# A change to a kernel

A Trainium2 kernel in raw Bass. Each change is traced through the code before it is run; then its result is given, and at the end why.

## The inputs

From the reference program:

~~~python
kernel_name = 'mk_pixart_resid_d4_seqx_r8_c10e00'
~~~

The reference program's inputs, by name, type and shape:

~~~text
x: float32 [64, 64, 128]
ctx_1024: float32 [64, 64, 128]
condB_tau: float32 [64]
fside_BxS2_0: float32 [64, 64]
condB_pt: float32 [64]
_lenS2: int32 [64]
L0_xcond_Wq: float32 [128, 128]
L0_xcond_bq: float32 [128]
L0_xcond_Wk: float32 [128, 128]
L0_xcond_bk: float32 [128]
L0_xcond_Wv: float32 [128, 128]
L0_xcond_bv: float32 [128]
L0_xcond_Wo: float32 [128, 128]
L0_xcond_bo: float32 [128]
L0_ffn_g_info: float32 [12, 2, 128]
L0_ffn_W_qkv: float32 [128, 384]
L0_ffn_W_proj: float32 [128, 128]
L0_ffn_b_proj: float32 [128]
L1_xcond_Wq: float32 [128, 128]
L1_xcond_bq: float32 [128]
L1_xcond_Wk: float32 [128, 128]
L1_xcond_bk: float32 [128]
L1_xcond_Wv: float32 [128, 128]
L1_xcond_bv: float32 [128]
L1_xcond_Wo: float32 [128, 128]
L1_xcond_bo: float32 [128]
L1_ffn_Wg: float32 [128, 8]
L1_ffn_We: float32 [128, 128]
L1_ffn_be: float32 [128]
L2_xcond_W_a: float32 [128, 128]
L2_xcond_W_c: float32 [128, 256]
L2_ffn_gate_w: float32 [128, 8]
L2_ffn_sh_gate: float32 [128, 256]
L2_ffn_sh_up: float32 [128, 256]
L2_ffn_sh_down: float32 [256, 128]
L2_ffn_rt_gate: float32 [8, 128, 256]
L2_ffn_rt_up: float32 [8, 128, 256]
L2_ffn_rt_down: float32 [8, 256, 128]
L3_xcond_Wq: float32 [128, 128]
L3_xcond_bq: float32 [128]
L3_xcond_Wk: float32 [128, 128]
L3_xcond_bk: float32 [128]
L3_xcond_Wv: float32 [128, 128]
L3_xcond_bv: float32 [128]
L3_xcond_Wo: float32 [128, 128]
L3_xcond_bo: float32 [128]
L3_ffn_Wr: float32 [8, 128]
L3_ffn_br: float32 [8]
L3_ffn_W1: float32 [8, 512, 128]
L3_ffn_b1: float32 [8, 512]
L3_ffn_W2: float32 [8, 128, 512]
L3_ffn_b2: float32 [8, 128]
~~~

## The kernel

This version passes the check below. Parts that the changes do not touch are left out, as marked.

~~~python
from contextlib import ExitStack
import numpy as np
import concourse.bass as bass
from concourse import mybir
from concourse.alu_op_type import AluOpType as ALU
ACT = mybir.ActivationFunctionType
AX = mybir.AxisListType
F32 = mybir.dt.float32
BF16 = mybir.dt.bfloat16
I32 = mybir.dt.int32
U32 = mybir.dt.uint32
B, S, D = 64, 64, 128
H, E = 16, 8
G = H // 2
TOK = B * S
TILES = TOK // 128
CHUNK = 512
CHUNKS = TOK // CHUNK
# ... lines 19 to 28 left out
UNIT = 4
UNITS = B // UNIT
RG = 4
HPR = H // RG
CST = [("ident", 128), ("v_mask", 16), ("add_left", 128), ("head4", HPR), ("heads_pad", 48),
       ("heads_rep", 128), ("mean_h", 8), ("first_w", NE), ("not_first", 256), ("upto", 128), ("below", 128),
       ("not_first8", 64), ("region", 64), ("idx_row", 64),
       ("idx_col", 1), ("half_f", 128), ("slot_no", SLOTS), ("row_no", TILES), ("spare_row", SLOTS)]
CST_AT = {}
CST_COLS = 0
# ... lines 39 to 41 left out
def constants():
# ... lines 43 to 46 left out
    parts = {
# ... lines 48 to 55 left out
        "not_first": np.tile(np.arange(TILES) > 0, NE)[None, :] + 0 * p[:, None],
# ... lines 57 to 64 left out
        "row_no": 128 * (SLOTS + np.arange(TILES))[None, :] + p[:, None],
        "spare_row": 128 * np.arange(SLOTS)[None, :] + p[:, None],
    }
    return np.concatenate([parts[n] for n, _ in CST], axis=1).astype(np.float32)
# ... lines 69 to 83 left out
def build(nc, a, out):
    ctx = ExitStack()
    with ctx:
# ... lines 87 to 90 left out
        def sem(name):
            return ctx.enter_context(nc.semaphore(name))
        X = sb("X", [128, TILES, D])
        ctxT = sb("ctxT", [128, TOK])
        QT = sb("QT", [128, TILES * (D + 2)])
        ROW = [D + 2, D + 1]
        rows_of_x = [QT[:, 0:TILES * w].rearrange("p (t d) -> p t d", d=w) for w in ROW]
# ... lines 98 to 101 left out
        cst = sb("cst", [128, CST_COLS])
        def const(name, rows=128):
            return cst[0:rows, CST_AT[name]:CST_AT[name] + dict(CST)[name]]
# ... lines 105 to 133 left out
        stats = sb("stats", [128, TILES, 6])
        lnw = sb("lnw", [128, 6, TILES])
        rstd = sb("rstd", [128, TILES])
        nmr = sb("nmr", [128, TILES])
# ... lines 138 to 151 left out
        rt = sb("rt", [128, 4, NE, TILES])
# ... lines 153 to 158 left out
        logit = sb("logit", [128, NE, TILES])
        oh = sb("oh", [128, NE, TILES])
# ... lines 161 to 173 left out
        gate = sb("gate", [128, 4, TILES])
# ... lines 175 to 177 left out
        be = sb("be", [128, D])
# ... lines 179 to 185 left out
        gcols = sb("gcols", [128, 2, TILES])
# ... lines 187 to 194 left out
        dest = sb("dest", [128, TILES], U32)
# ... lines 196 to 214 left out
        XS_ROWS = NE * TOK + (SLOTS - TILES) * 128
# ... lines 216 to 221 left out
        psS = [ps_sc[:, 512 * i:512 * i + 512] for i in range(2)]
        psP = [ps_sc[:, 1024 + 512 * i:1536 + 512 * i] for i in range(2)]
        psO = [ps_pt[:, 512 * i:512 * i + 512] for i in range(2)]
# ... lines 225 to 248 left out
        q_ready = sem("q_ready")
        k_ready = sem("k_ready")
# ... lines 251 to 255 left out
        bo_ready = sem("bo_ready")
        scores_ready = sem("scores_ready")
        max_ready = sem("max_ready")
        shifted = sem("shifted")
# ... lines 260 to 291 left out
        a_ready = sem("a_ready")
# ... lines 293 to 309 left out
        group_scan = sem("group_scan")
        group_rank = sem("group_rank")
        placed = sem("placed")
# ... lines 313 to 318 stand in the diff
        rows_back = [sem(f"rows_back{i}") for i in range(4)]
        numbered = sem("numbered")
        row_nos = sem("row_nos")
# ... lines 322 to 342 left out
        GROUPS = CHUNKS // 2
        GROUP_STEPS = 7
        by_group = lambda x: x[:, :, :].rearrange("p e t -> p (e t)").rearrange("p (q e t) -> p q e t", q=GROUPS, e=NE)
# ... lines 346 to 367 left out
        reg_masked = sem("reg_masked")
        reg_kept = sem("reg_kept")
        REG_STEPS = B // 4
        UPD_OF = [0, 1, 2, 6]
        units_before = [UNITS * l for l in range(5)]
# ... lines 373 to 381 left out
        def _(sp):
            sp.dma_start(ctxT[:, 0:1024], a["ctxT"][:, 0:1024]).then_inc(ctx_first, 16)
            sp.dma_start(cst[:, :], a["cst"]).then_inc(cst_loaded, 16)
# ... lines 385 to 404 left out
            for h in range(2):
                sp.dma_start(gcols[64 * h:64 * h + 64, 0, :], a["pt2"][h:h + 1, :].broadcast_to([64, TILES])).then_inc(l2_loaded, 16)
# ... lines 407 to 409 left out
            def zero_rows(m):
                sp.wait_ge(zero_ready, 1)
                zeros = slots[:, :, :].rearrange("p s e -> p (s e)")[:, 0:2 * ROW[m]]
                n = XS_ROWS // 256
                sp.dma_start(xs_dram[m].rearrange("(t p r) d -> p t (r d)", p=128, r=2),
                             zeros.unsqueeze(1).broadcast_to([128, n, 2 * ROW[m]])).then_inc(zeroed, 16)
# ... lines 416 to 420 left out
                        at = 32 * r + 3 * h + j
                        sp.dma_start(delta_r[at:at + 1, :].rearrange("o (p k) -> o p k", k=S),
                                     dlb[32 * h:32 * h + 32, j, :]).then_inc(rows_moved, 16)
# ... lines 424 to 430 stand in the diff
                for h in range(3):
                    src = clsb[:, h // 2, :].rearrange("c (p h k) -> c p h k", h=2, k=S)[:, :, h % 2, :]
                    sp.dma_start(class_r[32 * r + h:32 * r + h + 1, :].rearrange("o (c p k) -> o c p k", c=CHUNKS, k=S),
                                 src).then_inc(class_moved, 16)
# ... lines 435 to 441 stand in the diff
                sp.dma_start(maskR[j:j + 1, :].rearrange("o (t j k) -> o t j k", j=2, k=S)[:, :, j, :],
                             wmaskb_by_tile[j]).then_inc(win_rows, 16)
            sp.wait_ge(scores_ready, units_before[3])
            sp.dma_start(QT[:, 0:TOK].rearrange("p (t d) -> p t d", d=D),
                         a["ctx_1024"].rearrange("b s d -> (b s) d").rearrange("(t p) d -> p t d", p=128)).then_inc(ctx2_loaded, 16)
            def mixture(m):
# ... lines 448 to 474 left out
                sp.wait_ge(scattered, 16 * TILES * (m + 1))
# ... lines 476 to 493 left out
            for q in range(4):
                sp.wait_ge(x_updated, TILES * 7 + 8 * q + 8)
# ... lines 496 to 498 left out
        def _(pool):
# ... lines 500 to 508 left out
                pool.wait_ge(consts_ready, 3 + 2 * i)
                pool.memset(v_groups[rows, :, 1 - i, :], 0.0).then_inc(consts_ready, 1)
                pool.memset(v_groups[rows, :, i, E], 1.0).then_inc(consts_ready, 1)
            pool.wait_ge(consts_ready, 7)
# ... lines 513 to 523 stand in the diff
                        pool.tensor_tensor(
# ... lines 525 to 533 stand in the diff
                    pool.wait_ge(q_ready, CHUNKS + c + 1)
                    q = QT[:, CHUNK * c:CHUNK * c + CHUNK]
                    pool.tensor_tensor(sq[c], q, q, ALU.mult).then_inc(squared, 1)
# ... lines 537 to 544 left out
            def registers():
# ... lines 546 to 562 left out
                unrolled(REG_STEPS, 1, step)
            attention(0)
            classes()
            registers()
            attention(1)
            attention(2)
# ... lines 569 to 573 left out
            pool.tensor_tensor(rows, rows, gcols[:, 1, :].unsqueeze(2).broadcast_to([128, TILES, D]), ALU.mult).then_inc(gauss_ready, 1)
            def keep_xt(k, turn, u, live):
                wait_reuse(pool, c_in_psum, k - 1)
                pool.wait_ge(xt_ready, CHUNKS * 4 + k + 1)
                pool.sem_inc(slot_free, 1)
                pool.tensor_copy(xt2[u], xts[u][:, :]).then_inc(x2_copied, 1)
            pipeline(pool, CHUNKS, 2, 0, keep_xt)
            def mixture(m):
# ... lines 582 to 589 left out
                for q in range(GROUPS):
                    pool.wait_ge(placed, GROUPS * m + q + 1)
                    if m == 0:
                        pool.wait_ge(scored, 2 * q + 2)
# ... lines 594 to 599 stand in the diff
                    pool.wait_ge(e_y, before + k + 1)
                    pool.sem_inc(slot_free, 1)
                    pool.indirect_dma_start(ys_dram[:, :], bass.IndirectOffsetOnAxis(to_row[u // 4][:, u % 4:u % 4 + 1], 0),
# ... lines 603 to 614 left out
            attention(3)
            mixture(1)
        @block.vector
        def _(v):
# ... lines 619 to 634 left out
            def windows():
                v.wait_ge(cst_loaded, CST_DMAS * 16)
                v.wait_ge(l2_loaded, 80)
                v.tensor_scalar(winb[:, 2:3], winb[:, 0:1], -WINDOW, 0.0, ALU.add, ALU.max).then_inc(win_step, 1)
                v.tensor_scalar(winb[:, 3:4], winb[:, 0:1], WINDOW, None, ALU.add).then_inc(win_step, 1)
                v.tensor_copy(winb[:, 1:2], leni[:, :]).then_inc(win_step, 1)
                v.wait_ge(win_step, 3)
                v.tensor_tensor(winb[:, 3:4], winb[:, 3:4], winb[:, 1:2], ALU.min).then_inc(win_step, 1)
                v.tensor_scalar(wmask[:, 0, :], idx_row[0:64, :], winb[:, 2:3], -BIG, ALU.is_lt, ALU.mult).then_inc(win_step, 1)
                v.wait_ge(win_step, 5)
                v.tensor_scalar(wmask[:, 1, :], idx_row[0:64, :], winb[:, 3:4], -BIG, ALU.is_gt, ALU.mult).then_inc(win_step, 1)
                v.wait_ge(win_step, 6)
                v.tensor_tensor(wmaskb[:, :], wmask[:, 0, :], wmask[:, 1, :], ALU.min).then_inc(win_step, 1)
                v.tensor_scalar(gcols[:, 1, :], gcols[:, 0, :], idx_col, None, ALU.subtract).then_inc(gcol_step, 1)
                v.wait_ge(gcol_step, 1)
                v.tensor_tensor(gcols[:, 1, :], gcols[:, 1, :], gcols[:, 1, :], ALU.mult).then_inc(gcol_step, 1)
            def guides():
                v.wait_ge(g_loaded, 16)
                v.tensor_scalar(guide_pad, heads_pad, gcol[:, 0:1], None, ALU.mult).then_inc(sim_step, 1)
                v.tensor_tensor(gcol[:, 1:2], gcol[:, 0:1], gcol[:, 0:1], ALU.mult).then_inc(sim_step, 1)
            def tile_stats(ln, t):
                if ln == 0:
                    v.wait_ge(x_loaded, 64)
                else:
                    v.wait_ge(x_updated, TILES * (ln - 1) + t + 1)
                v.bn_stats(stats[:, bass.ds(t, 1), :].rearrange("p o c -> p (o c)"),
                           X[:, bass.ds(t, 1), :].rearrange("p o d -> p (o d)")).then_inc(stats_ready, 1)
            def norms(l):
                nonlocal n_ln
                v.wait_ge(stats_ready, TILES * (l + 1))
# ... lines 665 to 697 left out
            def take_values(l, c, slot):
                v.wait_ge(v_proj, CHUNKS * l + c + 1)
                v.tensor_copy(v_groups[0:64, bass.ds(c * CHUNKS * G, CHUNKS * G), 0, 0:E],
                              psO[slot][0:64, :].rearrange("p (g d) -> p g d", d=E)).then_inc(v_ready, 1)
# ... lines 702 to 710 left out
            def prepare(l, ln, tau):
                def step(k, turn, u, live):
# ... lines 713 to 718 left out
                    if live(2):
# ... lines 720 to 722 left out
                        v.scalar_tensor_tensor(
                            QT[:, bass.ds(c * CHUNK, CHUNK)].rearrange("p (b s) -> p b s", b=BPC),
                            psS[r][:, :].rearrange("p (b s) -> p b s", b=BPC), bqkv[:, l, 0:1],
                            tau[:, bass.ds(c * BPC, BPC)].unsqueeze(2).broadcast_to([128, BPC, S]),
                            ALU.add, ALU.mult).then_inc(q_ready, 1)
# ... lines 728 to 730 left out
            def attention(l):
                wb = units_before[l]
                masked = l == 1
                def scores(u):
                    n = wb + u
# ... lines 736 to 741 left out
                    if masked and u >= 2:
                        mix_registers(u - 2)
                    wait_reuse(v, p_turned, 4 * (n - 1))
                    for t in range(2):
                        g = slice(HPR * t, HPR * t + HPR)
                        v.wait_ge(max_ready, 2 * n + t + 1)
                        v.tensor_tensor(pr[:, t], sc[:, :, g], mx4[:, :, g].unsqueeze(3).broadcast_to([128, RG, HPR, S]),
                                        ALU.subtract).then_inc(shifted, 1)
                def values(u):
                    n = wb + u
# ... lines 752 to 758 left out
                def mix_registers(u):
                    of_reg = ots[:, :].rearrange("p (b s) -> p b s", s=S)[:, :, 0:REG]
                    v.wait_ge(o_evac, wb + u + 1)
                    v.scalar_tensor_tensor(of_reg, of_reg, 0.5, reg_out[:, UNIT * u:UNIT * u + UNIT, :],
                                           ALU.mult, ALU.add).then_inc(ots_mixed, 1)
                def update(u):
                    n = wb + u
                    t = 2 * u
                    v.wait_ge(y_ready, n + 1)
                    v.wait_ge(bo_added, TILES * l + t + 2)
                    xt = X[:, t:t + 2, :]
                    v.tensor_tensor(xt, psY[:, 0:256].rearrange("p (t d) -> p t d", d=D), xt, ALU.add).then_inc(x_updated, 2)
                def finish_registers():
                    v.wait_ge(reg_kept, REG_STEPS)
# ... lines 773 to 775 left out
                                    reg_all[:, :, 1, :], ALU.mult).then_inc(reg_ready, 1)
                    v.wait_ge(reg_ready, 1)
                for u in range(UNITS + 3):
                    if u < UNITS:
# ... lines 780 to 785 stand in the diff
                        values(u - 1)
                    if 2 <= u <= UNITS + 1:
                        update(u - 2)
# ... lines 789 to 791 left out
            def classes():
# ... lines 793 to 796 left out
                v.tensor_scalar(n2[0][:, :], psS[0][:, :], n2g[:, 0:1], None, ALU.mult).then_inc(sim_act, 1)
# ... lines 798 to 805 left out
                v.tensor_tensor(y, psS[1][:, :], y, ALU.mult).then_inc(sim_newton, 1)
# ... lines 807 to 827 left out
            def registers():
                kept = [xts[i][:, 0:8 * REG_ROWS] for i in range(2)]
                def step(k, turn, u, live):
                    s = u
                    if live(0):
                        sc = psS[s][:, 0:4 * S].rearrange("p (b s) -> p b s", b=4)
# ... lines 834 to 841 left out
                    if live(2):
# ... lines 843 to 845 left out
                        v.tensor_tensor(kept[s].rearrange(by_head, i=HPR, q=REG), psO[s][:, 0:8 * REG_ROWS].rearrange(by_head, i=HPR, q=REG),
                                        head4.unsqueeze(1).unsqueeze(3).broadcast_to([128, 8, HPR, REG]),
                                        ALU.mult).then_inc(reg_masked, 1)
                        v.wait_ge(reg_masked, k - 1)
                        v.tensor_reduce(reg_all[:, k - 2].rearrange("p j (b q) -> p (j b) q", q=REG),
                                        kept[s].rearrange("p (x i q) -> p x q i", i=HPR, q=REG), AX.X, ALU.add).then_inc(reg_kept, 1)
                unrolled(REG_STEPS, 2, step)
            def prepare_own():
                def step(k, turn, u, live):
# ... lines 855 to 857 left out
                    if live(1):
                        r = (u + 1) % 2
                        v.wait_ge(q_proj, CHUNKS + k)
                        v.tensor_scalar(QT[:, bass.ds((k - 1) * CHUNK, CHUNK)], psS[r][:, :], bqkv[:, 1, 0:1],
                                        float(E) ** -0.5, ALU.add, ALU.mult).then_inc(q_ready, 1)
                pipeline(v, CHUNKS, 2, 1, step)
            keys(0)
            v.wait_ge(w_loaded, W_DMAS * 16)
            v.wait_ge(bias_through, 1)
            v.tensor_tensor(bo[:, :, :].rearrange("p l d -> p (l d)"), psY[:, :],
# ... lines 868 to 875 stand in the diff
            classes()
            registers()
            attention(1)
# ... lines 879 to 881 left out
            attention(2)
# ... lines 883 to 885 left out
            def routing():
                n = 0
                by_tile = lambda x: x.rearrange("p e t -> p t e")
                best = lambda j: gate[:, j, :].unsqueeze(1).broadcast_to([128, NE, TILES])
# ... lines 890 to 894 left out
                v.scalar_tensor_tensor(rt[:, 1, :, :], rt[:, 0, :, :], 0.0, first_w.unsqueeze(2).broadcast_to([128, NE, TILES]),
# ... lines 896 to 901 left out
                v.tensor_copy(rt[:, 2, :, :], psO[0][:, 0:256].rearrange("p (e t) -> p e t", e=NE)).then_inc(route_step, 1)
# ... lines 903 to 908 left out
                v.tensor_tensor(flat(3), flat(3), psO[1][:, 0:256], ALU.add).then_inc(route_step, 1)
                v.wait_ge(route_step, n + 9)
            def mixture1():
                norms(3)
                def step(k, turn, u, live):
# ... lines 914 to 917 left out
                    if live(2):
                        r = u
                        v.wait_ge(route_pe, k - 1)
                        for h, ps in enumerate((psS[r], psO[r])):
# ... lines 922 to 950 left out
            def attention2():
                norms(4)
                def step(k, turn, u, live):
                    s, r = u, (u + 1) % 2
                    if live(1):
                        v.wait_ge(s2_ready, k)
                        wait_reuse(v, e2_ready, TPC * (k - 2))
                        v.tensor_reduce(nmx[r][:, :], psS[0][:, :].rearrange("p (t l) -> p t l", l=128), AX.X, ALU.max,
                                        negate=True).then_inc(nmx_ready, 1)
                    if live(0):
# ... lines 961 to 964 left out
                        v.tensor_copy(KT[:, bass.ds(k * CHUNK, CHUNK)], psP[0][:, :]).then_inc(a_ready, 1)
# ... lines 966 to 972 left out
                    if live(2):
# ... lines 974 to 978 left out
                        v.tensor_tensor(cx[s][:, :].rearrange("p (t d) -> p t d", d=D),
                                        psO[0][:, :].rearrange("p (t d) -> p t d", d=D),
# ... lines 981 to 983 left out
            def mixture(m):
# ... lines 985 to 990 left out
                def best_of(q):
                    n = GROUP_STEPS * (GROUPS * m + q)
# ... lines 993 to 1009 left out
                def place(q):
                    n = GROUP_STEPS * (GROUPS * m + q)
# ... lines 1012 to 1015 left out
                    v.wait_ge(group_rank, GROUPS * m + q + 1)
                    v.tensor_tensor(at[:, q], psP[q % 2][:, 0:64].rearrange("p (e t) -> p e t", e=NE), one[:, q],
# ... lines 1018 to 1024 left out
                    v.tensor_copy(dest[:, ts], gate[:, 1, ts]).then_inc(placed, 1)
                def step(k, turn, u, live):
# ... lines 1027 to 1031 left out
                    if live(2):
                        c = k - 2
                        v.wait_ge(route_pe, CHUNKS * (m + 1) + c + 1)
                        src = psO[c % 2][:, 0:NE * TPC].rearrange("p (t e) -> p e t", e=NE)
# ... lines 1036 to 1052 left out
                done(v.tensor_scalar(ei[:, 0, :], psO[0][:, 0:NE], 127.0, None, ALU.add))
# ... lines 1054 to 1075 left out
                def shared_step(k, turn, u, live):
                    if live(0):
                        for j in range(2):
# ... lines 1079 to 1081 left out
                            v.tensor_tensor(sh_h[u][j][:, :], sc2[j][:, :], psP[j][:, :], ALU.mult).then_inc(sh_hid, 1)
                    if live(1):
                        v.wait_ge(sh_out, k)
                        xc = X[:, bass.ds((k - 1) * TPC, TPC), :].rearrange("p t d -> p (t d)")
                        v.tensor_tensor(xc, psO[(u + 1) % 2][:, :], xc, ALU.add).then_inc(sh_added, 1)
                if m == 0:
                    pipeline(v, CHUNKS, 2, 1, shared_step)
                def expert_step(k, turn, u, live):
# ... lines 1090 to 1099 left out
                    if live(1):
                        r = (s + 1) % 2
                        if m == 0:
# ... lines 1103 to 1105 left out
                            v.scalar_tensor_tensor(hb[r][:, 0:F], psS[r][:, F:2 * F], score, act2[r][:, 0:F],
                                                   ALU.mult, ALU.mult).then_inc(e_h, 1)
                    if live(2):
                        v.wait_ge(e_hturned, before + k - 1)
                        wait_reuse(v, e_out, before + k - 3)
                        v.tensor_copy(hT[s][:, 0:F], psP[s][:, 0:F]).then_inc(e_hT, 1)
# ... lines 1112 to 1130 left out
            attention(3)
            mixture(1)
        @block.scalar
        def _(act):
# ... lines 1135 to 1148 left out
            def take_keys(l, c, slot):
                act.wait_ge(k_proj, CHUNKS * l + c + 1)
                act.activation(KT[:, bass.ds(c * CHUNK, CHUNK)], psP[slot][:, :], ACT.Identity,
                               bias=bqkv[:, l, 1:2]).then_inc(k_ready, 1)
            def take_upper_values(l, c, slot):
                act.wait_ge(v_proj, CHUNKS * l + c + 1)
                act.activation(v_groups[64:128, bass.ds(c * CHUNKS * G, CHUNKS * G), 1, 0:E],
                               psO[slot][64:128, :].rearrange("p (g d) -> p g d", d=E), ACT.Copy).then_inc(v_upper, 1)
# ... lines 1157 to 1163 left out
            def take_own(c):
# ... lines 1165 to 1168 left out
                act.activation(v_groups[0:64, c * CHUNKS * G:c * CHUNKS * G + CHUNKS * G, 0, 0:E],
                               psO[slot][0:64, :].rearrange("p (g d) -> p g d", d=E), ACT.Copy).then_inc(v_ready, 1)
            def attention(l):
                wb = units_before[l]
                def exponentials(u):
                    for t in range(2):
                        half_p = P_s[u % 2][:, 1024 * t:1024 * t + 1024]
                        act.wait_ge(shifted, 2 * (wb + u) + t + 1)
                        act.activation(half_p, half_p, ACT.Exp).then_inc(exp_ready, 1)
                def take_outputs(u):
                    n = wb + u
                    act.wait_ge(o_turned, n + 1)
                    wait_reuse(act, y_ready, n)
                    act.activation(ots[:, :], psY[:, 256:512], ACT.Copy).then_inc(o_evac, 1)
                def turned(u):
                    n = wb + u
                    wait_reuse(act, pv_ready, n)
                    for c in range(4):
                        act.wait_ge(p_turned, 4 * n + c + 1)
                        act.activation(P_t[:, 512 * c:512 * c + 512], ps_pt[:, 512 * (c % 2):512 * (c % 2) + 512],
                                       ACT.Copy).then_inc(p_evac, 1)
                for u in range(UNITS + 2):
                    if u >= 2:
                        take_outputs(u - 2)
                    if 1 <= u <= UNITS:
                        turned(u - 1)
                    if u < UNITS:
                        exponentials(u)
# ... lines 1197 to 1202 left out
            def registers():
                def step(k, turn, u, live):
                    s, r = u, (u + 1) % 2
                    if live(1):
                        act.wait_ge(reg_turned, k)
                        wait_reuse(act, reg_pv, k - 2)
                        act.activation(Pt[r][:, 0:4 * RG * REG_ROWS].rearrange("p (g q) -> p g q", q=REG_ROWS),
                                       psP[r].rearrange("p (g q) -> p g q", q=32)[:, :, 0:REG_ROWS], ACT.Copy).then_inc(reg_evac, 1)
# ... lines 1211 to 1216 left out
                unrolled(REG_STEPS, 1, step)
                act.wait_ge(reg_pv, REG_STEPS)
            act.wait_ge(w0_loaded, 32)
# ... lines 1220 to 1228 stand in the diff
            registers()
            attention(1)
            rstds(2)
            keys(2)
            prepare(2)
            attention(2)
# ... lines 1235 to 1248 left out
            def attention2():
                rstds(4)
                def step(k, turn, u, live):
                    s, r = u, (u + 1) % 2
                    if live(4):
                        act.wait_ge(cx_turned, k - 3)
                        wait_reuse(act, c_in_psum, k - 5)
                        act.activation(cxT[s][:, :], psP[1][:, :], ACT.Copy).then_inc(cxT_ready, 1)
                    if live(3):
                        act.wait_ge(at_turned, k - 2)
                        wait_reuse(act, cx_in_psum, k - 4)
                        act.activation(at2[r][:, :], psO[1][:, :], ACT.Copy).then_inc(at_ready, 1)
                    if live(2):
# ... lines 1262 to 1264 left out
                        for t in range(TPC):
                            act.activation(sc2[s][:, 128 * t:128 * t + 128], psS[0][:, 128 * t:128 * t + 128], ACT.Exp,
# ... lines 1267 to 1269 left out
                    if live(4):
                        act.wait_ge(c_in_psum, k - 3)
                        wait_reuse(act, x_updated, TILES * 4 + TPC * (k - 5))
                        act.activation(th[s][:, :], psS[1][:, :], ACT.Tanh).then_inc(th_ready, 1)
                pipeline(act, CHUNKS, 2, 4, step)
            mixture1()
            def mixture(m):
# ... lines 1277 to 1292 left out
                if m == 0:
                    def shared_step(k, turn, u, live):
                        for j in range(2):
                            act.wait_ge(sh_gate, 2 * k + j + 1)
                            wait_reuse(act, sh_hid, 2 * k + j - 1)
                            act.activation(sc2[j][:, :], psS[j][:, :], ACT.Silu).then_inc(sh_act, 1)
                    pipeline(act, CHUNKS, 2, 0, shared_step)
                def expert_step(k, turn, u, live):
                    s = u % 2
                    if live(1):
                        r = (s + 1) % 2
                        act.wait_ge(e_hidden, before + k)
                        if m == 0:
                            wait_reuse(act, e_h, before + k - 2)
                            score = by_row(xl[(u + 7) % 8 // 4], m)[:, (u + 3) % 4, D + 1:D + 2]
                            act.activation(act2[r][:, 0:F], psS[r][:, 0:F], ACT.Silu, scale=score).then_inc(e_act, 1)
                        else:
                            wait_reuse(act, e_hturned, before + k - 2)
                            act.activation(hb[r][:, 0:F], psS[r][:, 0:F], ACT.Relu).then_inc(e_h, 1)
                    if live(3):
# ... lines 1313 to 1316 left out
                        act.activation(ys[us // 4][:, 128 * (us % 4):128 * (us % 4) + 128], psO[(s + 1) % 2][:, 0:128],
# ... lines 1318 to 1325 left out
            prepare(6)
            attention(3)
            mixture(1)
# ... lines 1329 to 1334 stand in the diff
                    pe.wait_ge(xn_half, TPC // 2 * (CHUNKS * SHARED_LN.index(ln) + k + 1))
            def project_kv(l, c, src, slot):
                w = W[l]
                wait_reuse(pe, k_ready, CHUNKS * l + c - 1)
                pe.matmul(psP[slot][:, :], w[:, 1, :], src, start=True, stop=True).then_inc(k_proj, 1)
                wait_reuse(pe, v_ready, CHUNKS * l + c - 1)
                wait_reuse(pe, v_upper, CHUNKS * l + c - 1)
                for b in range(BPC):
                    for i in range(2):
                        mm = pe.matmul(psO[slot][64 * i:64 * i + 64, 64 * b:64 * b + 64], src[:, S * b:S * b + S],
# ... lines 1345 to 1352 left out
            def prepare(l, ln, kept=None):
                w = W[l]
                def step(k, turn, u, live):
# ... lines 1356 to 1362 left out
                    if live(1):
# ... lines 1364 to 1366 left out
                        wait_reuse(pe, q_ready, CHUNKS * l + k - 2)
                        x_t = xts[r][:, :] if kept is None else kept[:, bass.ds(c * CHUNK, CHUNK)]
                        pe.matmul(psS[r][:, :], w[:, 0, :], x_t, start=True, stop=True).then_inc(q_proj, 1)
                pipeline(pe, CHUNKS, 2, 1, step)
            def attention(l):
                wb = units_before[l]
                masked = l == 1
# ... lines 1374 to 1376 left out
                pe.wait_ge(q_ready, CHUNKS * (l + 1))
                if masked:
                    pe.wait_ge(class_moved, 16 * CLASS_ROWS)
                    pe.wait_ge(reg_shifted, REG_STEPS)
                    pe.wait_ge(reg_evac, REG_STEPS)
                def scores(u):
                    n = wb + u
                    pe.wait_ge(staged, 2 * (n + 1))
                    wait_reuse(pe, shifted, 2 * n)
                    for r in range(RG):
                        rows = slice(32 * r, 32 * r + (3 if masked else 6))
                        row = (class_r if masked else delta_r)[rows, 2 * S * u:2 * S * u + 2 * S]
                        row = row.rearrange("o (p k) -> o p k", k=S).unsqueeze(2)
                        bank = ps_sc[:, 512 * r:512 * r + 512].rearrange("p (t i k) -> p t i k", t=2, i=HPR)
                        if masked:
                            for t in range(2):
                                pe.matmul(bank[:, t], class_l[rows, 128 * (2 * u + t):128 * (2 * u + t) + 128],
                                          row[:, t].broadcast_to([3, HPR, S]), start=(t == 0), stop=False, skip_group_check=True)
                        else:
                            pe.matmul(bank, add_l[rows, :], row.broadcast_to([6, 2, HPR, S]), start=True, stop=False,
# ... lines 1397 to 1403 left out
                                               QT[rows, at:at + S], keys_by_head[u % 2][rows, 2 * t + b, :, :],
                                               start=False, stop=(t == 1), skip_group_check=True)
                    mm.then_inc(scores_ready, 1)
# ... lines 1407 to 1414 stand in the diff
                        mm = pe.transpose(ps_pt[:, 512 * (c % 2) + 128 * r:512 * (c % 2) + 128 * r + 128],
                                          P_s[u % 2][:, at:at + 128], ident)
                    mm.then_inc(p_turned, 1)
                def values(u, c):
                    n = wb + u
# ... lines 1420 to 1432 left out
                def turn_outputs(u):
                    n = wb + u
                    pe.wait_ge(ots_ready, n + 1)
                    wait_reuse(pe, x_updated, TILES * UPD_OF[l] + 2 * u if u else 0)
# ... lines 1437 to 1439 left out
                def project(u):
                    n = wb + u
                    pe.wait_ge(o_evac, n + 1)
                    if masked:
                        pe.wait_ge(ots_mixed, u + 1)
                    for t in range(2):
                        mm = pe.matmul(psY[:, 128 * t:128 * t + 128], ots[:, 128 * t:128 * t + 128], w[:, 3, :],
                                       start=True, stop=True)
                    mm.then_inc(y_ready, 1)
# ... lines 1449 to 1454 stand in the diff
                        turn(u - 1, 0)
                        turn(u - 1, 1)
                        values(u - 1, 0)
                        turn(u - 1, 2)
                    if u >= 2:
                        project(u - 2)
                    if 1 <= u <= UNITS:
                        values(u - 1, 1)
# ... lines 1463 to 1468 stand in the diff
                for j in range(TPC):
                    mm = pe.transpose((psT, psY)[u][:, 128 * j:128 * j + 128], xn[u][:, j, :], ident)
                mm.then_inc(xt_in_psum, 1)
            def ranks():
                pe.wait_ge(route_step, 5)
                cols = oh[:, :, :].rearrange("p e t -> p (e t)")
                pe.matmul(psO[0][:, 0:256], ones128[:, :], cols, start=True, stop=True).then_inc(rank_ready, 1)
                pe.matmul(psO[1][:, 0:256], upto, cols, start=True, stop=True).then_inc(rank_ready, 1)
            def mixture1():
                pe.wait_ge(w1f_loaded, 48)
                def step(k, turn, u, live):
                    if live(0):
                        turn_x(3, k, u)
                    if live(1):
# ... lines 1483 to 1485 left out
                        for j in range(TPC):
                            mm = pe.matmul((psS[r], psO[r])[j // 2][:, (NE + D) * (j % 2):(NE + D) * (j % 2 + 1)],
# ... lines 1488 to 1491 left out
            def attention2():
# ... lines 1493 to 1496 left out
                def step(k, turn, u, live):
                    s, r = u, (u + 1) % 2
                    if live(3):
                        pe.wait_ge(cx_ready, k - 2)
                        wait_reuse(pe, cxT_ready, k - 3)
                        for j in range(TPC):
                            mm = pe.transpose(psP[1][:, 128 * j:128 * j + 128], cx[r][:, 128 * j:128 * j + 128], ident)
                        mm.then_inc(cx_turned, 1)
                    if live(2):
                        pe.wait_ge(e2_ready, TPC * (k - 1))
                        wait_reuse(pe, at_ready, k - 2)
                        for j in range(TPC):
                            mm = pe.transpose(psO[1][:, 128 * j:128 * j + 128], sc2[s][:, 128 * j:128 * j + 128], ident)
                        mm.then_inc(at_turned, 1)
                    if live(1):
                        pe.wait_ge(xt_ready, CHUNKS * 4 + k)
                        pe.wait_ge(a_ready, k)
                        wait_reuse(pe, e2_ready, TPC * (k - 1))
                        pe.matmul(psS[0][:, :], half[:, :], maskR[0:2, bass.ds((k - 1) * CHUNK, CHUNK)], start=True, stop=False)
                        for j in range(TPC):
                            mm = pe.matmul(psS[0][:, 128 * j:128 * j + 128], xts[r][:, 128 * j:128 * j + 128],
                                           KT[:, bass.ds((k - 1) * CHUNK + 128 * j, 128)], start=False, stop=(j == TPC - 1))
                        mm.then_inc(s2_ready, 1)
                    if live(0):
                        turn_x(4, k, u)
                        wait_reuse(pe, a_ready, k)
                        pe.matmul(psP[0][:, :], wa[:, 0, :], ctxT[:, bass.ds(k * CHUNK, CHUNK)], start=True, stop=True).then_inc(a_in_psum, 1)
                    if live(3):
# ... lines 1525 to 1527 left out
                        for j in range(TPC):
                            cols = slice(128 * j, 128 * j + 128)
                            pe.matmul(psS[1][:, cols], xt2[r][:, cols], wa[:, 2, :], start=True, stop=False)
                            mm = pe.matmul(psS[1][:, cols], cxT[r][:, cols], wa[:, 1, :], start=False, stop=True)
                        mm.then_inc(c_in_psum, 1)
                    if live(2):
                        pe.wait_ge(at_ready, k - 1)
                        wait_reuse(pe, cx_ready, k - 2)
                        for j in range(TPC):
                            mm = pe.matmul(psO[0][:, 128 * j:128 * j + 128], at2[s][:, 128 * j:128 * j + 128],
                                           QT[:, bass.ds((k - 2) * CHUNK + 128 * j, 128)], start=True, stop=True)
                        mm.then_inc(cx_in_psum, 1)
                pipeline(pe, CHUNKS, 2, 3, step)
# ... lines 1541 to 1546 stand in the diff
                def rank(q):
                    pe.wait_ge(group_scan, GROUPS * m + q + 1)
                    wait_reuse(pe, placed, GROUPS * m + q - 1)
                    at = psP[q % 2][:, 0:64]
# ... lines 1551 to 1556 left out
                def step(k, turn, u, live):
# ... lines 1558 to 1565 left out
                    if live(1):
# ... lines 1567 to 1569 left out
                        for j in range(TPC):
                            mm = pe.matmul(psO[c % 2][:, NE * j:NE * j + NE], KT[:, CHUNK * c + 128 * j:CHUNK * c + 128 * j + 128],
# ... lines 1572 to 1574 left out
                for q in range(GROUPS):
                    mm = pe.matmul(psO[0][:, 0:NE], ones128[:, :], so_far(q).rearrange("p e t -> p (e t)"),
                                   start=(q == 0), stop=(q == GROUPS - 1))
                mm.then_inc(counted, 1)
                pe.wait_ge(experts_loaded, 16 * (6 if m == 0 else 10))
                def shared_step(k, turn, u, live):
                    if live(0):
                        for j in range(2):
                            for half, ps, made, free, n in ((0, psS, sh_gate, sh_act, 2 * k + j - 1), (1, psP, sh_up, sh_hid, 2 * k + j - 1)):
# ... lines 1584 to 1587 left out
                    if live(1):
# ... lines 1589 to 1593 left out
                        for t in range(TPC):
                            for j in range(2):
                                at = (NE + 1) * 512 + NE * 256 + 128 * j
# ... lines 1597 to 1602 stand in the diff
                    pe.wait_ge(sh_added, CHUNKS)
                pe.wait_ge(place_step, PLACE_STEPS[m + 1])
                if m == 1:
# ... lines 1606 to 1609 left out
                def expert_step(k, turn, u, live):
# ... lines 1611 to 1616 left out
                    if live(1):
# ... lines 1618 to 1622 left out
                        mm = pe.matmul(psS[r][:, :], xT[r], wv[:, bass.ds(e_in * 512, 512)], start=True, stop=(m == 0))
                        if m == 1:
                            mm = pe.matmul(psS[r][:, :], onesr[:, :], b1r[:, bass.ds(e_in * 512, 512)], start=False, stop=True)
# ... lines 1626 to 1628 left out
                    if live(2):
                        pe.wait_ge(e_h, before + k - 1)
                        wait_reuse(pe, e_hT, before + k - 3)
                        for j in range(F // 128):
                            mm = pe.transpose(psP[s][:, 128 * j:128 * j + 128], hb[s][:, 128 * j:128 * j + 128], ident)
                        mm.then_inc(e_hturned, 1)
                    if live(3):
# ... lines 1636 to 1638 left out
                        for j in range(F // 128):
                            mm = pe.matmul(psO[r][:, 0:128], hT[r][:, 128 * j:128 * j + 128],
                                           wv[:, bass.ds(e_back * F + (w_out_at + 128 * j), 128)], start=(j == 0),
                                           stop=(m == 0 and j == F // 128 - 1))
                        if m == 1:
                            mm = pe.matmul(psO[r][:, 0:128], onesr[:, :], b2r[:, bass.ds(e_back * D, D)], start=False, stop=True)
                        mm.then_inc(e_out, 1)
                pipeline(pe, tiles, 8, 3, expert_step)
            def classes():
# ... lines 1648 to 1658 left out
                pe.wait_ge(q_ready, 2 * CHUNKS)
                by_chunk(psS[1], guide_pad, lambda c: QT[:, CHUNK * c:CHUNK * c + CHUNK])
                own(0)
                pe.wait_ge(squared, CHUNKS)
                by_chunk(psS[0], heads_pad, lambda c: sq[c])
# ... lines 1664 to 1669 left out
            def registers():
                def mask(k):
                    wait_reuse(pe, reg_shifted, k - 1)
                    pe.matmul(psS[k % 2][:, 0:4 * S], ident8[:, k // 2:k // 2 + 1].broadcast_to([CHUNKS, 128]),
                              clsb[:, 5, 256 * (k % 2):256 * (k % 2) + 256], start=True, stop=False,
                              skip_group_check=True).then_inc(reg_masks, 1)
                def step(k, turn, u, live):
                    s, r = u, (u + 1) % 2
                    if live(0):
                        pe.wait_ge(reg_staged, k + 1)
                        pe.wait_ge(k_ready, CHUNKS + k // 2 + 1)
                        pe.wait_ge(reg_masks, k + 1)
                        for b in range(4):
                            at = k * 4 * S + S * b
                            for g in range(RG):
                                rows = slice(32 * g, 32 * g + 32)
                                mm = pe.matmul(psS[s][32 * g:32 * g + REG_ROWS, S * b:S * b + S],
# ... lines 1687 to 1689 left out
                        if k + 1 < REG_STEPS:
                            mask(k + 1)
                    if live(1):
                        pe.wait_ge(reg_exp, k)
                        pe.wait_ge(k_ready, CHUNKS * 2)
                        wait_reuse(pe, reg_evac, k - 2)
                        for b in range(4):
                            mm = pe.transpose(psP[r][:, 128 * b:128 * b + 128],
                                              reg_p[r][:, 128 * b:128 * b + 128], ident)
                        mm.then_inc(reg_turned, 1)
                    if live(2):
                        pe.wait_ge(reg_evac, k - 1)
                        pe.wait_ge(reg_values, k - 1)
                        wait_reuse(pe, reg_masked, k - 3)
                        by_group = Pt[s][:, 0:4 * RG * REG_ROWS].rearrange("p (b g q) -> p g b q", b=4, g=RG)
                        for b in range(4):
                            for g in range(RG):
                                pe.matmul(psO[s][32 * g:32 * g + 32, REG_ROWS * b:REG_ROWS * b + REG_ROWS],
                                          sc2[s][:, 128 * b + 32 * g:128 * b + 32 * g + 32],
                                          by_group[:, g, b, :], start=True, stop=True)
                        for g in range(RG):
                            mm = pe.matmul(psO[s][32 * g:32 * g + 32, 4 * REG_ROWS:8 * REG_ROWS], ones128[:, 0:32],
# ... lines 1712 to 1715 left out
                unrolled(REG_STEPS, 2, step)
# ... lines 1717 to 1724 left out
            pe.wait_ge(bo_ready, 1)
            prepare(0, 0)
            pe.wait_ge(rows_moved, 16 * DELTA_ROWS)
            attention(0)
# ... lines 1729 to 1731 left out
            attention(1)
            keys(2)
            prepare(2, 2)
            attention(2)
# ... lines 1736 to 1743 left out
            attention(3)
            mixture(1)
LAYERS = ("L0_xcond", "L1_xcond", "L3_xcond")
def kernel(**inputs):
# ... lines 1748 to 1765 left out
    arrays["cst"] = constants()
# ... lines 1767 to 1770 left out
    arrays["pt2"] = np.ascontiguousarray(i["condB_pt"].reshape(TILES, 2).T)
    arrays["condB_pt"] = np.ascontiguousarray(i["condB_pt"].reshape(TILES, 2).T).reshape(B, 1)
    arrays["lenS2"] = np.ascontiguousarray(i["_lenS2"].reshape(TILES, 2).T).reshape(B, 1)
# ... lines 1774 to 1788 left out
~~~

## The check

Each version is built for the chip and then run in the instruction-level simulator with its race detector on. The run must end, and the outputs must be finite and agree with the reference within bounds. A version can fail by a data race, a semaphore race, a deadlock, NaN or inf, wrong values, a read of memory that it has not written, or a refusal by the build. The simulator fills memory that was never written with NaN and refuses most reads of bytes that still belong to an earlier tile.

## Change 1, to the kernel above

~~~diff
--- before.py
+++ after.py
@@ -313,6 +313,7 @@
         counted = sem("counted")
         score_act = sem("score_act")
         scattered = sem("scattered")
+        nearly_out = sem("nearly_out")
         experts_loaded = sem("experts_loaded")
         tiles_loaded = [sem(f"tiles_loaded{i}") for i in range(2)]
         rows_out = [sem(f"rows_out{i}") for i in range(2)]
@@ -424,7 +425,8 @@
             sp.wait_ge(rows_moved, 16 * DELTA_ROWS)
             sp.dma_start(dl[:, 1, :], a["L3_ffn_b1"]).then_inc(b_loaded, 16)
             sp.dma_start(b2l[:, 1, :], a["L3_ffn_b2"]).then_inc(b_loaded, 16)
-            zero_rows(0)
+            for m in range(2):
+                zero_rows(m)
             sp.wait_ge(sim_step, 12)
             sp.wait_ge(sim_pool, 6)
             for r in range(RG):
@@ -435,7 +437,6 @@
                 for h in range(2):
                     sp.dma_start(class_l[32 * r + h:32 * r + h + 1, :].rearrange("o (c k) -> o c k", c=CHUNKS),
                                  clsb[:, 3 + h, :]).then_inc(class_moved, 16)
-            zero_rows(1)
             sp.wait_ge(win_step, 7)
             sp.wait_ge(win_filled, 1)
             for j in range(2):
@@ -513,11 +514,9 @@
             def attention(l):
                 wb = units_before[l]
                 pool.wait_ge(w_loaded, W_DMAS * 16)
-                pool.wait_ge(q_ready, CHUNKS * (l + 1))
-                pool.wait_ge(bo_ready, 1)
-                pool.wait_ge(k_ready, CHUNKS * (l + 1))
-                for u in range(UNITS):
+                def stage(u):
                     by_head = keys_by_head[u % 2]
+                    pool.wait_ge(k_ready, CHUNKS * l + u // 2 + 1)
                     wait_reuse(pool, scores_ready, wb + u - 1)
                     for h in range(2):
                         at = (u * UNIT + 2 * h) * S
@@ -525,9 +524,19 @@
                             by_head[:, 2 * h:2 * h + 2, :, :],
                             KT[:, at:at + 2 * S].rearrange("p (b k) -> p b k", k=S).unsqueeze(2).broadcast_to([128, 2, HPR, S]),
                             head4.unsqueeze(1).unsqueeze(3).broadcast_to([128, 2, HPR, S]), ALU.mult).then_inc(staged, 1)
+                def add_bias(u):
                     t = 2 * u
                     pool.tensor_tensor(X[:, t:t + 2, :], X[:, t:t + 2, :], bo[:, l, :].unsqueeze(1).broadcast_to([128, 2, D]),
                                        ALU.add).then_inc(bo_added, 2)
+                stage(0)
+                stage(1)
+                pool.wait_ge(q_ready, CHUNKS * (l + 1))
+                pool.wait_ge(bo_ready, 1)
+                add_bias(0)
+                add_bias(1)
+                for u in range(2, UNITS):
+                    stage(u)
+                    add_bias(u)
             pool.tensor_copy(ident8[:, :], ident[0:CHUNKS, 0:CHUNKS]).then_inc(consts_ready, 1)
             def classes():
                 for c in range(CHUNKS):
@@ -594,6 +603,8 @@
                     for t in range(8 * q, 8 * q + 8):
                         pool.indirect_dma_start(xs_dram[m][:, :], bass.IndirectOffsetOnAxis(dest[:, t:t + 1], 0),
                                                 rows_of_x[m][:, t, :], None).then_inc(scattered, 16)
+                        if m == 1 and t == TILES - 7:
+                            pool.sem_inc(nearly_out, 1)
                 def put_back(k, turn, u, live):
                     if u % 4 == 0:
                         pool.wait_ge(row_nos, before // 4 + 2 * turn + u // 4 + 1)
@@ -780,6 +791,9 @@
                         scores(u)
                         if masked and u == 0:
                             finish_registers()
+                    elif l == 0 and u == UNITS:
+                        windows()
+                        guides()
                     elif masked and u < UNITS + 2:
                         mix_registers(u - 2)
                     if 1 <= u <= UNITS:
@@ -868,8 +882,6 @@
                             bo[:, :, :].rearrange("p l d -> p (l d)"), ALU.add).then_inc(bo_ready, 1)
             norms(0)
             prepare(0, 0, tau_s)
-            windows()
-            guides()
             attention(0)
             norms(1)
             prepare_own()
@@ -1220,9 +1232,9 @@
             keys(0)
             rstds(0)
             prepare(0)
+            attention(0)
             act.wait_ge(gcol_step, 2)
             act.activation(gcols[:, 1, :], gcols[:, 1, :], ACT.Exp, scale=-1.0 / DEV_POW).then_inc(gauss_ready, 1)
-            attention(0)
             rstds(1)
             prepare(1)
             classes()
@@ -1329,6 +1341,10 @@
         @block.tensor
         def _(pe):
             pe.wait_ge(w0_loaded, 32)
+            as_bf16 = cst[:, 0:256].bitcast(BF16)
+            def keep_clock(bank, n):
+                for _ in range(n):
+                    pe.matmul(bank, as_bf16[:, 0:128], as_bf16, start=True, stop=True)
             def normalised(ln, k):
                 pe.wait_ge(xn_ready, TPC * (CHUNKS * ln + k + 1))
                 if ln in SHARED_LN:
@@ -1407,8 +1423,6 @@
                 def turn(u, c):
                     n = wb + u
                     pe.wait_ge(exp_ready, 2 * n + c // 2 + 1)
-                    if masked and u == 0:
-                        pe.wait_ge(reg_masked, REG_STEPS)
                     wait_reuse(pe, p_evac, 4 * n + c - 1)
                     for r in range(RG):
                         at = 1024 * (c // 2) + 256 * r + 128 * (c % 2)
@@ -1449,6 +1463,14 @@
                 for u in range(UNITS + 2):
                     if u < UNITS:
                         scores(u)
+                    if u == 0:
+                        if masked:
+                            pe.wait_ge(reg_masked, REG_STEPS)
+                        keep_clock(psO[1], 18)
+                    if u == UNITS:
+                        pe.wait_ge(shifted, 2 * (wb + UNITS))
+                    if u >= UNITS:
+                        keep_clock(psS[0], 5)
                     if u >= 2:
                         turn_outputs(u - 2)
                     if 1 <= u <= UNITS:
@@ -1463,6 +1485,8 @@
                         turn(u - 1, 3)
                         values(u - 1, 2)
                         values(u - 1, 3)
+                if l != 1:
+                    keep_clock(psS[0], 18)
             def turn_x(ln, k, u):
                 normalised(ln, k)
                 wait_reuse(pe, xt_ready, CHUNKS * ln + k - 1)
@@ -1541,6 +1565,9 @@
             def mixture(m):
                 ln, F, tiles, before = MOE[m]
                 pe.wait_ge(mw_loaded, 48)
+                if m == 0:
+                    pe.wait_ge(a_ready, CHUNKS)
+                    keep_clock(psP[0], 28)
                 one, scan = by_group(oh), by_group(rt[:, 2])
                 flat = lambda x, q: x[:, q].rearrange("p e t -> p (e t)")
                 so_far = lambda q: scan[:, q, :, 7:8]
@@ -1597,6 +1624,10 @@
                                 mm = pe.matmul(psO[r][:, 128 * t:128 * t + 128], sh_h[r][j][:, 128 * t:128 * t + 128],
                                                wv[:, at:at + 128], start=(j == 0), stop=(j == 1))
                         mm.then_inc(sh_out, 1)
+                if m == 1:
+                    pe.wait_ge(placed, GROUPS * 2)
+                    pe.wait_ge(nearly_out, 1)
+                    keep_clock(psP[1], 36)
                 if m == 0:
                     pe.wait_ge(placed, GROUPS)
                     pipeline(pe, CHUNKS, 2, 1, shared_step)
~~~

### Trace

1. Hunks, in order.
 - `nearly_out`: one new semaphore.
 - SP: `zero_rows(1)` moves from after the class rows to directly after `zero_rows(0)`. It reads `slots`, writes `xs_dram[1]` and increments `zeroed`.
 - Pool `attention`: split into `stage` (`KT` to `keys_by_head`, `staged`) and `add_bias` (`X`, `bo_added`). The `k_ready` wait becomes per unit, and units 0 and 1 are staged before the `q_ready` and `bo_ready` waits.
 - Pool `mixture`: `sem_inc(nearly_out)` at m = 1, t = 25.
 - DVE: `windows()` and `guides()` move into attention(0) at u = 16.
 - ScalarE: the `gcols` Exp moves behind attention(0).
 - PE: `keep_clock` writes dummy bf16 matmuls into psO[1], psS[0], psP[0] and psP[1]. The `reg_masked` wait moves from `turn` to after `scores(0)`. New waits on `shifted`, `a_ready`, `placed` and `nearly_out`.

2. `nearly_out`. It has one increment, at `t == TILES - 7`. TILES = 32, so t = 25, which lies in q = 3 (24..31), so the line is reached once in m = 1. PE waits for 1, so no other increment can meet that wait. The total number of semaphores cannot be formed from the printed lines.

3. `zero_rows`. Each call waits `zero_ready` 1 and reads `2 * ROW[m]` elements of `slots` (260, then 258). The destinations are different DRAM tensors. Does `zeroed` become ambiguous? Both DMAs add 16 to it, and before the change SP also had no wait on `zeroed` between them, so the set of possible counts is the same. The consumer's line is left out. The later SP waits (`sim_step` 12, `win_step` 7) keep their order.

4. Pool `stage`, chunk arithmetic. A unit reads 4*64 = 256 columns of `KT` and a chunk is 512, so units 0 and 1 need chunk 0, units 2 and 3 chunk 1, and unit 15 chunk 7. `CHUNKS * l + u // 2 + 1` gives 1, 1, 2 and 8 for l = 0. `take_keys` writes chunk c and increments `k_ready` in that order on ScalarE, a strict FIFO queue. Each read is covered.

5. Pool `stage`, slots. `wait_reuse(pool, scores_ready, wb + u - 1)`: for l = 2, wb = 32, stage(0) waits 31 (unit 14 of layer 1, the last reader of slot 0) and stage(1) waits 32. stage(2) waits 33, so unit 0 of layer 2 has been scored. That scoring needs `staged` 2*33 and `q_ready`, neither of which waits on add_bias. No cycle.

6. Does an early `stage` overwrite memory that the preparation still uses? In layer 1, pool `classes` has already waited `q_ready` up to CHUNKS + 8, so the moved wait changes nothing there. In layer 3, `k_ready` above 24 comes only after ScalarE's mixture(0). In layers 0, 2 and 3 the staging can now overlap prepare. Whether `keys_by_head` shares bytes with preparation buffers is in left-out declarations, as is the pool's own `cst_loaded` wait before it reads `head4`. No printed line shows an overlap or a missing wait; both stay open.

7. `add_bias`. X is written only after `q_ready` CHUNKS*(l+1) and `bo_ready`, as before. From unit 2 the order is stage, then add_bias. `update(u)` waits `bo_added` TILES*l + 2u + 2, and the increments run 2, 4, ... in unit order. Sound.

8. DVE move. The branch is `elif l == 0 and u == UNITS`; the masked branch below it can only be true for l = 1, so nothing is lost, and `values(15)` still runs. `windows` waits only on DMA loads and its own steps. Consumers: `sim_step` 12 comes after `classes`; SP's `win_step` 7 comes after that; ScalarE's `gcol_step` 2 now follows ScalarE's attention(0). Had that wait stayed in front, ScalarE would not exponentiate and DVE could not reach u = 16; the same diff moves it. Pool's use of `gcols` is after attention(2). Closed by that moved wait.

9. `keep_clock` operands. `cst[:, 0:256]` as BF16 is 512 columns; the stationary operand is 128 columns, the output [128, 512] fp32, one bank. The Trainium skill on PSUM allows one 2 KiB bank per matmul. The stationary half-words come from the identity (0x0000 and 0x3F80), so the products copy moving half-words. Contents of `add_left` are left out, but the result is never meant to be read. Each group is start and stop.

10. psO[1] at u = 0. Earlier readers in layers 0 and 2 are `take_values` (DVE) and `take_upper_values` (ScalarE). PE has waited `q_ready` CHUNKS*(l+1); those increments are DVE work behind `keys` in the order shown for layer 0, and the projected x comes from ScalarE's prepare, behind its keys. In layer 1 the readers are the register products, and `pe.wait_ge(reg_masked, REG_STEPS)` now stands right before the matmuls. That is 16, the last masked read. DVE's registers precede its attention(1), so the wait is reachable. Later, `turn(0, 1)` rewrites all 512 columns before ScalarE reads them.

11. psS[0] at u = 16 and 17. The bank held scores row group 0. PE waits `shifted` 2*(wb+16), so DVE's last subtraction, and its maxima before it, are finished. Can DVE get there? scores(15) needs `scores_ready`, issued, and `p_turned` 4*(wb+14), unit 13, turned by PE at u = 14. In layer 1, `mix_registers(13)` comes first and needs `o_evac` wb+14: PE's turn_outputs(13) ran at u = 15, and ScalarE's take_outputs(13) needs only project(12), run at u = 14. No cycle. At the end, `if l != 1: keep_clock(psS[0], 18)` follows the same wait, and no later reader exists until PE writes again.

12. Are stale bits or data harmful? The whole-bank dummies leave `has_written` set, as the full 128-partition score matmuls already did. The printed next users (`q_proj`, `mask`) start with start=True. `ident` transposes overwrite, and `rank`'s reads cover columns 0:64; its start flag is left out.

13. psP[0] in mixture(0). It was last read by `v.tensor_copy(KT..., psP[0])`, which increments `a_ready` once a chunk. `pe.wait_ge(a_ready, CHUNKS)` covers the eighth copy. In attention2 psP[1] carries the turned context, a different bank.

14. psP[1] in mixture(1). `place(q)` reads psP[q % 2] and then increments `placed`; GROUPS = 4, so 8 means that q = 3 of m = 1 is done. Can `nearly_out` hang? Pool's scatter waits `placed`, which needs PE's `rank`, earlier in PE's program; SP waits `scattered` before the expert rows, so the scatter cannot need PE's expert work. Expert transposes write psP afterwards on the same engine.

15. Weighing. Every PSUM bank that the dummy matmuls take is preceded by a count covering its last reader, and each moved wait is reachable. The riskiest new access is `keep_clock(psS[0], 5)` beside DVE's last score reads, closed by `pe.wait_ge(shifted, 2 * (wb + UNITS))`. The remaining doubt is the early staging: unseen sharing of `keys_by_head` bytes, or unseen ordering of `head4`, would show as a data race. The forecast is a pass.

Verdict before the run: it passes the check (chance of passing: 72 in 100).

### Result

The version passed the check. It also gave the right result on a Trainium2 chip.

## Why change 1 passed

A near version failed with a semaphore race:

~~~text
SemaphoreRace: PE (I-17484) waits for semaphore $188 scattered >= 928, which can be met by Pool (I-1576) (incremented it to 528), Pool (I-1579) (incremented it to 544), Pool (I-1582) (incremented it to 560), Pool (I-1585) (incremented it to 576), Pool (I-1588) (incremented it to 592), Pool (I-1591) (incremented it to 608), Pool (I-1594) (incremented it to 624), Pool (I-1597) (incremented it to 640), Pool (I-1601) (incremented it to 656), Pool (I-1604) (incremented it to 672), Pool (I-1607) (incremented it to 688), Pool (I-1610) (incremented it to 704), Pool (I-1613) (incremented it to 720), Pool (I-1616) (incremented it to 736), Pool (I-1619) (incremented it to 752), Pool (I-1622) (increment [cut]
~~~

From that version to this one:

~~~diff
--- before.py
+++ after.py
@@ -314,4 +314,5 @@
         score_act = sem("score_act")
         scattered = sem("scattered")
+        nearly_out = sem("nearly_out")
         experts_loaded = sem("experts_loaded")
         tiles_loaded = [sem(f"tiles_loaded{i}") for i in range(2)]
@@ -603,4 +604,6 @@
                         pool.indirect_dma_start(xs_dram[m][:, :], bass.IndirectOffsetOnAxis(dest[:, t:t + 1], 0),
                                                 rows_of_x[m][:, t, :], None).then_inc(scattered, 16)
+                        if m == 1 and t == TILES - 7:
+                            pool.sem_inc(nearly_out, 1)
                 def put_back(k, turn, u, live):
                     if u % 4 == 0:
@@ -1624,5 +1627,5 @@
                 if m == 1:
                     pe.wait_ge(placed, GROUPS * 2)
-                    pe.wait_ge(scattered, 16 * (TILES * 2 - 6))
+                    pe.wait_ge(nearly_out, 1)
                     keep_clock(psP[1], 36)
                 if m == 0:
~~~

The easiest place to break is the pacing wait in front of `keep_clock(psP[1], 36)`. The near version had `pe.wait_ge(scattered, 16 * (TILES * 2 - 6))`, that is 16 * 58 = 928. The 58th scatter is t = 25 of m = 1, but that pass issues 32 scatters, each adding 16 to the same semaphore, up to 1024. The message names that wait and lists Pool increments from 528, the first scatter of m = 1, as able to meet it.

The rule is in the message, and the Trainium skill on DMA gives the ground: the writes of DMAs are not ordered among themselves, and with several in flight on one semaphore an intermediate count does not say which have landed.

This version has `pool.sem_inc(nearly_out, 1)` under `m == 1 and t == TILES - 7`. It runs once, so `pe.wait_ge(nearly_out, 1)` has one possible setter. It reports that Pool has reached that point, not that the scatters landed, and the dummy matmuls need no more: their bank is guarded by `pe.wait_ge(placed, GROUPS * 2)`. The rows still have SP's `sp.wait_ge(scattered, 16 * TILES * (m + 1))`, for m = 1 the full total 1024.

The trace in hindsight. Step 2 decided it: one increment, reached only at t = 25 of m = 1, "so no other increment can meet that wait". Step 14 adds that the wait is reachable and that `placed` 8 guards psP[1]. Step 15 ranked the psS[0] matmuls as riskiest instead; the near version failed at the wait of step 2.

Step 6 left open shared bytes of `keys_by_head` and the order of `head4`; the passing run settles both for the checker. Steps 3, 12 and 13 leaned partly on left-out lines: the `zeroed` consumer, the start flag in `rank`, and the order of the PE calls before `mixture`.

To carry over. When a wait is added only to time filler work, check whether its count is a partial count of a semaphore that several in-flight DMAs raise; here a separate semaphore incremented once by the issuing engine passed where the partial count raced.
